# A change to a kernel

A Trainium2 kernel in raw Bass. Each change is traced through the code before it is run; then its result is given, and at the end why.

## The inputs

The reference program's inputs, by name, type and shape:

~~~text
L0_attn_x: float32 [16, 512, 128]
L0_attn_qkv_w: float32 [128, 128]
L0_attn_temp: float32 [16, 1]
L0_attn_out_w: float32 [128, 128]
L0_attn_out_b: float32 [128]
L0_ffn_W1: float32 [4, 128, 512]
L0_ffn_b1: float32 [4, 512]
L0_ffn_W2: float32 [4, 512, 128]
L0_ffn_b2: float32 [4, 128]
L0_ffn_Wg: float32 [128, 4]
L0_ffn_bg: float32 [4]
L1_attn_w_qkv: float32 [128, 384]
L1_attn_w_proj: float32 [128, 128]
L1_attn_b_proj: float32 [128]
L1_ffn_expert_sel: float32 [32, 128]
L1_ffn_keys: float32 [32, 128, 64]
L1_ffn_values: float32 [32, 64, 128]
~~~

## The kernel

This version passes the check below. Parts that the changes do not touch are left out, as marked.

~~~python
from contextlib import ExitStack
import numpy as np
import concourse.bass as bass
from concourse import mybir
ALU = mybir.AluOpType
ACT = mybir.ActivationFunctionType
AXX = mybir.AxisListType.X
F32 = mybir.dt.float32
F32R = mybir.dt.float32r
BF16 = mybir.dt.bfloat16
FP16 = mybir.dt.float16
P = 128
D = 128
BATCH, SEQ = 16, 512
BLK = SEQ // P
TILES = BATCH
PAIRS = TILES // 2
HEADS, HD = 16, 8
# ... lines 19 to 22 left out
PER1 = P // FF1
TOP1 = 4
LEAD = 3
BIG = 3.0e38
LN_EPS = 1e-5
GROUPS, HPG = 4, 4
# ... lines 29 to 35 stand in the diff
def token_constants():
    c = {}
    c["ident"] = np.eye(P, dtype=np.float32)
    s = np.zeros((P, E0, P), np.float32)
    for e in range(E0):
        s[e, e, :] = 1
    c["sel_expert"] = s.reshape(P, -1)
    s = np.zeros((P, FB1, P), np.float32)
    for part in range(3):
        for e in range(E1):
            s[part * E1 + e, e // PER1, (e % PER1) * FF1:(e % PER1 + 1) * FF1] = 1
# ... lines 47 to 82 left out
def macaron(nc, x_in, w, const, out):
    whole = ExitStack()
    with whole:
# ... lines 86 to 89 left out
        ps = whole.enter_context(nc.psum_tensor("ps", [P, 8, 512], F32))
        x = persistent("x", [P, TILES * BLK, D])
        ident = persistent("ident", [P, P])
# ... lines 93 to 120 left out
        first = early_sb("first", [P, BLK])
# ... lines 122 to 162 left out
        def ffn1_memory():
            with ExitStack() as own:
                def sb(name, shape, dt=F32):
                    return own.enter_context(nc.sbuf_tensor(name, shape, dt))
                m = dict(
# ... lines 168 to 170 left out
                    parts=sb("parts", [P, BLK, 3 * E1], BF16),
# ... lines 172 to 182 left out
        w_o = late_sb("w_o", [P, P])
# ... lines 184 to 188 left out
        qk_hl = [late_sb(f"qk_hl{b}", [P, 2, 2, SEQ], F32R) for b in range(2)]
        ident_r = late_sb("ident_r", [P, P], F32R)
        k_pad = late_sb("k_pad", [P, HEADS, SEQ], F32R)
        q_st = late_sb("q_st", [P, 2, SEQ], F32R)
        q_sh = late_sb("q_sh", [P, 2, SEQ], F32R)
        qmax = late_sb("qmax", [P, 2, HPG, BLK])
        shift = late_sb("shift", [P, 2, BLK, P], F32R)
        with ExitStack() as once_own:
            stage_l = [once_own.enter_context(nc.sbuf_tensor(f"stage_l{b}", [P, 2048], F32)) for b in range(2)]
        prob = late_sb("prob", [P, HP, BLK, SEQ])
        prob_lo = late_sb("prob_lo", [P, HP, BLK, SEQ], FP16)
        v32 = late_sb("v32", [P, BLK, D])
        vrest = late_sb("vrest", [P, 2, BLK, D])
        v_parts = [late_sb(f"v_parts{b}", [P, BLK, HEADS, VC], BF16) for b in range(2)]
        o_sum = late_sb("o_sum", [P, HPG * BLK, HD])
        o_rcp = late_sb("o_rcp", [P, HPG * BLK])
        o_all = late_sb("o_all", [P, BLK, D])
        oT = late_sb("oT", [P, SEQ])
# ... lines 207 to 212 left out
        def sig(ph, name):
            ph = KIND[ph]
            if (ph, name) not in signals:
                signals[ph, name] = sem(f"{name}_{ph}")
            return signals[ph, name]
        class Chain:
            def __init__(self, eng, s, per_tile):
                self.eng, self.s, self.per, self.n, self.t = eng, s, per_tile, 0, 0
            def tile(self, t):
                assert self.n in (0, self.per), (self.n, self.per, self.s)
                self.t, self.n = t, 0
            def step(self, ins):
                self.n += 1
                return ins.then_inc(self.s, 1)
            def settle(self):
                self.eng.wait_ge(self.s, self.t * self.per + self.n)
            def settle_alone(self):
                pass_wait(self.eng, self.s, self.t * self.per + self.n)
        passed = {}
        def pass_wait(eng, s, value):
            if eng not in passed:
                passed[eng] = sem(f"passed{len(passed)}")
            eng.wait_ge(s, value)
            eng.sem_inc(passed[eng], 1)
# ... lines 237 to 248 left out
        TR, SM = 0, 1
# ... lines 250 to 253 left out
        PASS1, PASS2, OB, MISC = 0, 2, 6, 7
        def prob_hi(s):
            return prob[:, s].bitcast(BF16).rearrange("p b (n two) -> p b n two", two=2)[:, :, :, 1]
        def wide(bank, rows=P, dt=F32):
            v = ps[0:rows, bank, :]
            return v if dt == F32 else v.bitcast(dt)
        def rows4(bank):
            return ps[:, bank, :].rearrange("p (b n) -> p b n", b=BLK)
# ... lines 262 to 265 left out
        def _(sp):
            xv = x_in.rearrange("t (p b) d -> p t b d", p=P)
            xs = x[:, :, :].rearrange("p (t b) d -> p t b d", b=BLK)
            sp.dma_start(ident[:], const["ident"]).then_inc(consts, 16)
# ... lines 270 to 274 left out
            for part in range(3):
                sp.dma_start(bias_f[E0 * part:E0 * part + E0, 0, :], views["b1"]).then_inc(consts, 16)
                sp.dma_start(bias_f[part:part + 1, 1, :], views["b2"]).then_inc(consts, 16)
# ... lines 278 to 291 left out
            for n, (dst, src) in enumerate([
# ... lines 293 to 295 left out
                sp.dma_start(dst, src).then_inc(sig(4, "tables"), 16)
# ... lines 297 to 301 left out
            with sp.Fori(0, TILES) as t:
                sp.wait_ge(sig(5, "x_done"), (t + TILES) * 4 + 4)
# ... lines 304 to 306 left out
        def _(pool):
# ... lines 308 to 313 left out
            def rstd_of(ph):
                def head(t, p):
                    ve = sig(ph, "var_eps")
                    pass_wait(pool, sig(ph, "meanvar"), t + 1)
                    pool.tensor_scalar(var_eps[:], meanvar[:, :, 1], LN_EPS, None, ALU.add).then_inc(ve, 1)
                    pool.wait_ge(ve, t + 1)
                    pool.tensor_tensor(rstd[:], var_eps[:], neg_half[:], ALU.pow).then_inc(sig(ph, "rstd"), 1)
                return head
            def low_parts(ph, m):
                def body(t, p, more):
                    for fb in range(FB1):
                        if fb in POOL_FB:
                            pool.wait_ge(sig(ph, "hi"), t * FB1 + fb + 1)
                            pool.tensor_tensor(m["lo"][:, fb % 4, :], m["m32"][:, fb % 4, :],
                                               m["hi"][:, fb % 4, :].bitcast(F32),
                                               ALU.subtract).then_inc(sig(ph, "lo_pool"), 1)
                        if fb == 0 and more:
                            rstd_of(ph)(t + 1, 1 - p)
                return body
            for ph in range(3):
# ... lines 334 to 337 left out
                with pool.Fori(FIRST[ph], FIRST[ph] + TILES) as t:
                    rstd_of(ph)(t, 0)
                barrier(pool, ph + 1)
            for ph in (3, 4, 5):
                if ph in FFN1_PH:
                    m = ffn1_mem
                    for b in range(2):
                        last = pool.memset(m["gateT"][b][:], 0.0)
                    last.then_inc(sig(ph, "zeroed"), 1)
                    over_tiles(pool, ph, rstd_of(ph), low_parts(ph, m))
                else:
                    pool.memset(shift[:].bitcast(F32), 0.0)
                    for b in range(2):
# ... lines 351 to 388 stand in the diff
        def _(act):
            def copy(o, i):
                return act.activation(o, i, ACT.Copy)
            def transposed(ph, t, p):
                act.wait_ge(sig(ph, "tr"), t + 1)
                copy(xnT[:], wide(TR)).then_inc(sig(ph, "xnT"), 1)
                copy(xnT_hl[p][:, 0, :], wide(TR)).then_inc(sig(ph, "x_hi"), 1)
            def ffn0(ph):
                def hot(t, p):
                    act.wait_ge(sig(ph, "hotT"), t + 1)
                    src = wide(SM, dt=BF16)[0:3 * E0, 512:1024]
                    copy(onehotT[p][0:3 * E0, :], src).then_inc(sig(ph, "onehotT"), 1)
# ... lines 401 to 405 left out
                def body(t, p, more):
                    for fb in range(FB0):
                        act.wait_ge(sig(ph, "h"), t * FB0 + fb + 1)
                        act.activation(g32[:, fb, :], wide(H0 + fb % 2), ACT.Gelu).then_inc(sig(ph, "gelu"), 1)
                        act.wait_ge(sig(ph, "gelu"), t * FB0 + fb + 1)
                        copy(g_hi[:, fb, :], g32[:, fb, :]).then_inc(sig(ph, "g_hi"), 1)
                        if fb == 1 and more:
                            transposed(ph, t + 1, 1 - p)
                    if more:
                        hot(t + 1, 1 - p)
                over_tiles(act, ph, head, body)
            def ffn1(ph):
# ... lines 418 to 433 left out
                def body(t, p, more):
# ... lines 435 to 450 left out
            def attention0():
# ... lines 452 to 465 left out
                def body(t, p, more):
                    second(t, p)
                    if more:
                        head(t + 1, 1 - p)
                over_tiles(act, ph, head, body)
# ... lines 471 to 489 stand in the diff
                    copy(xnT_hl[p][:, 0, :], wide(MISC)).then_inc(sig(ph, "x_hi"), 1)
                def head_b(t, p):
                    act.wait_ge(sig(ph, "v"), t + 1)
                    copy(v32[:], rows4(MISC)).then_inc(sig(ph, "v32"), 1)
                def exps(t, h):
                    s = h % HP
                    for half in range(2):
                        act.wait_ge(sig(ph, "st"), t * 2 * HEADS + 2 * h + half + 1)
                        b0 = PASS2 + 2 * half
                        act.activation(prob[:, s, 2 * half:2 * half + 2, :], ps[:, b0:b0 + 2, :], ACT.Exp,
                                       scale=SCALE).then_inc(sig(ph, "prob"), 1)
# ... lines 501 to 528 stand in the diff
            attention0()
            barrier(act, 2)
            ffn0(2)
            barrier(act, 3)
            ffn1(3)
            barrier(act, 4)
# ... lines 535 to 539 left out
        def _(dve):
            def copy(o, i):
                return dve.tensor_copy(o, i)
            def sub(o, a, b):
                return dve.tensor_tensor(o, a, b, ALU.subtract)
            once = Chain(dve, sem("dve_once"), 0)
            def unstage(n, pieces):
                cols = (staged + list(views["staged_late"]))[n][1]
                src = (stage[n % 2] if n < len(staged) else stage_l[n - len(staged)])[:, 0:cols]
# ... lines 549 to 554 left out
                dve.sem_inc(stage_free, 1)
# ... lines 556 to 562 left out
            def normalise(ph, t, part):
                if part == 0:
                    if ph > 0:
                        dve.wait_ge(sig(ph - 1, "x_done"), (t - FIRST[ph] + FIRST[ph - 1]) * 4 + 4)
# ... lines 567 to 569 left out
                    pass_wait(dve, sig(ph, "stats"), t + 1)
# ... lines 571 to 580 left out
            def x_low(ph, t, p):
                dve.wait_ge(sig(ph, "x_hi"), t + 1)
                sub(xnT_hl[p][:, 1, :], xnT[:], xnT_hl[p][:, 0, :].bitcast(F32)).then_inc(sig(ph, "x_lo"), 1)
# ... lines 584 to 614 left out
            dve.sem_inc(setup, 1)
            def ffn0(ph):
                rc = Chain(dve, sig(ph, "route_steps"), 8)
                ac = Chain(dve, sig(ph, "add_steps"), BLK * E0)
                def route(t, p):
# ... lines 620 to 643 left out
                    dve.sem_inc(sig(ph, "hot"), 1)
                def masked(t, p, e):
                    dve.wait_ge(sig(ph, "mask"), t * E0 + e + 1)
                    dve.tensor_tensor(x_masked[p][:, e], xnT_hl[p][:].bitcast(F32),
                                      wide(MASK + e % 2).unsqueeze(1).broadcast_to([P, 2, SEQ]),
                                      ALU.mult).then_inc(sig(ph, "x_masked"), 1)
                def g_low(t, fb):
                    dve.wait_ge(sig(ph, "g_hi"), t * FB0 + fb + 1)
                    sub(g_lo[:, fb], g32[:, fb], g_hi[:, fb].bitcast(F32)).then_inc(sig(ph, "g_lo"), 1)
                def add_y(t, p, tb):
# ... lines 654 to 662 left out
                    dve.sem_inc(sig(ph, "x_done"), 1)
# ... lines 664 to 672 left out
                def body(t, p, more):
# ... lines 674 to 694 left out
            def ffn1(ph):
                m = ffn1_mem
                rc = Chain(dve, sig(ph, "route_steps"), 11)
                def top(t, p):
# ... lines 699 to 718 left out
                    cur = m["gate"][:]
                    for part in range(3):
                        to = m["parts"][:, :, E1 * part:E1 * part + E1]
                        rc.step(copy(to, cur))
                        rc.settle()
                        if part < 2:
                            rc.step(sub(m["rest"][:, part], cur, to))
                            rc.settle()
                            cur = m["rest"][:, part]
                    dve.sem_inc(sig(ph, "gates"), 1)
                def low(t, fb):
                    if fb not in POOL_FB:
                        dve.wait_ge(sig(ph, "hi"), t * FB1 + fb + 1)
                        sub(m["lo"][:, fb % 4], m["m32"][:, fb % 4], m["hi"][:, fb % 4].bitcast(F32))\
                            .then_inc(sig(ph, "lo_dve"), 1)
# ... lines 734 to 738 left out
                def body(t, p, more):
                    n, q = t + 1, 1 - p
                    for fb in range(FB1):
                        dve.wait_ge(sig(ph, "relu"), t * FB1 + fb + 1)
                        dve.tensor_tensor(m["m32"][:, fb % 4], m["relu"][:, fb % 4], wide(G1 + fb % 2),
                                          ALU.mult).then_inc(sig(ph, "m"), 1)
# ... lines 745 to 756 left out
                    dve.scalar_tensor_tensor(out=x_tile(ph, t), in0=rows4(TR), scalar=0.5, in1=x_tile(ph, t),
                                             op0=ALU.mult, op1=ALU.add).then_inc(sig(ph, "x_done"), 4)
                over_tiles(dve, ph, head, body)
            def attention0():
# ... lines 761 to 763 left out
                def head(t, p):
# ... lines 765 to 775 left out
                    dve.sem_inc(sig(ph, "norm_ind"), 1)
# ... lines 777 to 791 left out
                    dve.sem_inc(sig(ph, "pi"), 1)
                def body(t, p, more):
# ... lines 794 to 809 left out
                    dve.scalar_tensor_tensor(out=outT[:], in0=w32[p][:], scalar=dots[:, 1:2], in1=pi_rows[:],
                                             op0=ALU.mult, op1=ALU.mult).then_inc(sig(ph, "outT"), 1)
# ... lines 812 to 819 left out
                    dve.sem_inc(sig(ph, "x_done"), 4)
                over_tiles(dve, ph, head, body)
            def attention1():
# ... lines 823 to 826 left out
                def rotary(t, p, i):
                    if i == 0:
                        rp.tile(t)
                    dve.wait_ge(sig(ph, "qk"), t * 4 + i + 1)
                    dve.tensor_tensor(rope[:, i % 2], wide(MISC), (cos_t, sin_t)[i % 2][:],
                                      ALU.mult).then_inc(sig(ph, "qk_read"), 1)
                    if i % 2:
                        dve.wait_ge(sig(ph, "qk_read"), t * 4 + i + 1)
                        rp.step(dve.tensor_tensor(rope[:, 2], rope[:, 0], rope[:, 1], ALU.add))
                        rp.settle()
                        rp.step(copy(qk_hl[p][:, i // 2, 0], rope[:, 2]))
                        rp.settle()
                        rp.step(sub(qk_hl[p][:, i // 2, 1], rope[:, 2], qk_hl[p][:, i // 2, 0].bitcast(F32)))
                        rp.settle()
                        dve.sem_inc(sig(ph, "qk_hl"), 1)
                def maxima(t, g, j):
                    for b in range(BLK):
# ... lines 844 to 859 stand in the diff
                    dve.wait_ge(sig(ph, "pv"), (t * GROUPS + g + 1) * HPG)
                    o = ps[:, OB, 0:HPG * BLK * VC].rearrange("p (n c) -> p n c", c=VC)
                    oc.step(dve.tensor_reduce(o_sum[:], o[:, :, 0:3 * HD].rearrange("p n (k d) -> p n d k", k=3),
                                              AXX, ALU.add))
                    oc.step(dve.reciprocal(o_rcp[:], o[:, :, 3 * HD]))
                    oc.settle()
                    dve.sem_inc(sig(ph, "o_read"), 1)
                    to = o_all[:].rearrange("p b (h d) -> p h b d", d=HD)[:, HPG * g:HPG * g + HPG]
                    src = o_sum[:].rearrange("p (j b) d -> p j b d", j=HPG)
                    rcp = o_rcp[:].rearrange("p (j b) -> p j b", j=HPG)
                    for j in range(HPG):
                        last = dve.tensor_tensor(to[:, j], src[:, j],
                                                 rcp[:, j].unsqueeze(2).broadcast_to([P, BLK, HD]), ALU.mult)
                    oc.step(last)
                    oc.settle()
                    if g == GROUPS - 1:
                        dve.sem_inc(sig(ph, "o_all"), 1)
                def head(t, p):
                    normalise(ph, t, 0)
                    normalise(ph, t, 1)
# ... lines 880 to 908 stand in the diff
                    xc.settle()
                    xc.step(dve.tensor_tensor(x_tile(ph, t), x_tile(ph, t),
# ... lines 911 to 916 stand in the diff
            unstage(4, (keys_hl[:, 0], keys_hl[:, 1]))
            unstage(5, (flat(vals_hl[:, 0]), flat(vals_hl[:, 1])))
            barrier(dve, 1)
            dve.wait_ge(sig(1, "zeroed"), 1)
            attention0()
# ... lines 922 to 935 left out
            dve.sem_inc(sig(4, "weights"), 1)
# ... lines 937 to 941 left out
        def _(pe):
# ... lines 943 to 946 left out
            def transpose_in(ph, t, bank):
                pe.wait_ge(sig(ph, "xn"), t + 1)
                for b in range(BLK):
                    last = pe.transpose(rows4(bank)[:, b], xn[:, b], ident[:])
                last.then_inc(sig(ph, "tr"), 1)
            def route(ph, t, weights, n):
                pe.wait_ge(sig(ph, "xnT"), t + 1)
                for b in range(BLK):
                    dst = ps[:, SM, b * E0:b * E0 + E0] if n == E0 else rows4(SM)[:, b, 0:n]
                    last = pe.matmul(dst, xnT[:, b * P:b * P + P], weights, start=True, stop=True)
                last.then_inc(sig(ph, "lg"), 1)
            def ffn0(ph):
                def hotT(t):
                    pe.wait_ge(sig(ph, "hot"), t + 1)
                    dst = wide(SM, dt=BF16)[0:3 * E0, 512:1024]
# ... lines 962 to 971 left out
                def up(t, p, fb):
                    dst = wide(H0 + fb % 2)
# ... lines 974 to 983 left out
                def down(t, tb):
                    dst = wide(Y0 + tb % 2)
                    if tb >= 2:
                        pe.wait_ge(sig(ph, "x_done"), t * BLK + tb - 1)
# ... lines 988 to 1005 left out
                def body(t, p, more):
# ... lines 1007 to 1023 left out
            def ffn1(ph):
# ... lines 1025 to 1041 left out
                def down(t, fb):
                    k = sum(f in POOL_FB for f in range(fb + 1))
                    if fb in POOL_FB:
                        pe.wait_ge(sig(ph, "lo_pool"), t * len(POOL_FB) + k)
                    else:
                        pe.wait_ge(sig(ph, "lo_dve"), t * (FB1 - len(POOL_FB)) + fb + 1 - k)
# ... lines 1048 to 1060 left out
                def body(t, p, more):
# ... lines 1062 to 1082 left out
            def attention0():
# ... lines 1084 to 1094 left out
                def body(t, p, more):
                    pe.wait_ge(sig(ph, "pi"), t + 1)
                    for b in range(BLK):
                        last = pe.transpose(rows4(PT)[:, b], pi[p][:, b], ident[:])
                    last.then_inc(sig(ph, "piT"), 1)
                    pe.wait_ge(sig(ph, "piT_sb"), t + 1)
                    pe.matmul(wide(PR), head_rows[:], piT[:], start=True, stop=True)\
                      .then_inc(sig(ph, "pi_rows"), 1)
                    if more:
                        head(t + 1, 1 - p)
                    pe.wait_ge(sig(ph, "outT"), t + 1)
                    for b in range(BLK):
                        last = pe.matmul(rows4(YA)[:, b], outT[:, b * P:b * P + P], qkv_f[:, 1],
                                         start=True, stop=True)
                    last.then_inc(sig(ph, "y"), 1)
                over_tiles(pe, ph, head, body)
            def attention1():
                ph = 4
                def queries(t, g, p, name):
                    s = stack_sel[:, g]
                    pe.matmul(wide(MISC), s[:, 0], qk_hl[p][:, 0, 0], start=True, stop=False)
                    last = pe.matmul(wide(MISC), s[:, 1], qk_hl[p][:, 0, 1], start=False, stop=True)
                    if name == "qsh":
                        for b in range(BLK):
# ... lines 1119 to 1156 stand in the diff
                    if h == 0:
                        pe.wait_ge(sig(ph, "v_parts"), t + 1)
                    hi = prob_hi(s)
                    for qb in range(BLK):
                        o0 = ((h % HPG) * BLK + qb) * VC
                        dst = ps[:, OB, o0:o0 + VC]
                        c = slice(qb * P, qb * P + P)
                        for kb in range(BLK):
                            v = v_parts[p][:, kb, h]
                            pe.matmul(dst, hi[:, kb, c], v, start=(kb == 0), stop=False)
                            last = pe.matmul(dst, prob_lo[:, s, kb, c], v, start=False, stop=(kb == BLK - 1))
                    last.then_inc(sig(ph, "pv"), 1)
                def head_v(t, p):
                    pe.wait_ge(sig(ph, "x_hi"), t + 1)
                    for b in range(BLK):
                        last = pe.matmul(rows4(MISC)[:, b], xnT[:, b * P:b * P + P], w_v[:], start=True,
                                         stop=True)
                    last.then_inc(sig(ph, "v"), 1)
# ... lines 1175 to 1236 stand in the diff
            ffn0(0)
            barrier(pe, 1)
            attention0()
            barrier(pe, 2)
            ffn0(2)
            barrier(pe, 3)
# ... lines 1243 to 1295 left out
~~~

## The check

Each version is built for the chip and then run in the instruction-level simulator with its race detector on. The run must end, and the outputs must be finite and agree with the reference within bounds. A version can fail by a data race, a semaphore race, a deadlock, NaN or inf, wrong values, a read of memory that it has not written, or a refusal by the build. The simulator fills memory that was never written with NaN and refuses most reads of bytes that still belong to an earlier tile.

## Change 1, to the kernel above

~~~diff
--- before.py
+++ after.py
@@ -29,7 +29,9 @@
 VC = 3 * HD + 1
 SCALE = HD ** -0.5
 POOL_FB = (2, 5, 8, 11, 14)
-POOL_H = (3, 6, 9, 12, 15)
+POOL_KB = 2
+AHEAD = 5
+EARLY = 3
 FIRST = (0, 0, TILES, 0, 0, TILES)
 KIND = (0, 1, 0, 3, 4, 3)
 HP = 2
@@ -351,38 +353,46 @@
                         pool.memset(v_parts[b][:, :, :, VC - 1:VC], 1.0)
                     pool.memset(k_pad[:].bitcast(F32), 0.0).then_inc(sig(4, "zeroed"), 1)
                     vc = Chain(pool, sig(4, "v_steps"), 5)
+                    def value_part(t, p, i):
+                        parts = v_parts[p]
+                        src = v32[:].rearrange("p b (h d) -> p b h d", d=HD)
+                        rest = [vrest[:, k].rearrange("p b (h d) -> p b h d", d=HD) for k in range(2)]
+                        if i == 0:
+                            vc.tile(t)
+                            pass_wait(pool, sig(4, "v32"), t + 1)
+                        part, cur = i // 2, [src, rest[0], rest[1]][i // 2]
+                        for b in range(BLK):
+                            to = parts[:, b, :, HD * part:HD * part + HD]
+                            if i % 2 == 0:
+                                last = pool.tensor_copy(to, cur[:, b])
+                            else:
+                                last = pool.tensor_tensor(rest[part][:, b], cur[:, b], to, ALU.subtract)
+                        vc.step(last)
+                        vc.settle_alone()
+                        if i == 4:
+                            pool.sem_inc(sig(4, "v_parts"), 1)
+                    def step4(t, p, h, more):
+                        n, q = t + 1, 1 - p
+                        if h == 3 and more:
+                            rstd_of(4)(n, q)
+                        pool.wait_ge(sig(4, "prob"), t * 2 * HEADS + 2 * h + 2)
+                        s, kb = h % HP, slice(BLK - POOL_KB, BLK)
+                        pool.tensor_tensor(prob_lo[:, s, kb], prob[:, s, kb], prob_hi(s)[:, kb],
+                                           ALU.subtract).then_inc(sig(4, "lo_pool"), 1)
+                        if 6 <= h < 11 and more:
+                            value_part(n, q, h - 6)
                     def head4(t, p):
                         rstd_of(4)(t, p)
-                        vp = v_parts[p][:].rearrange("p b h c -> p b h c")
-                        src = v32[:].rearrange("p b (h d) -> p b h d", d=HD)
-                        r = [vrest[:, i].rearrange("p b (h d) -> p b h d", d=HD) for i in range(2)]
-                        vc.tile(t)
-                        pass_wait(pool, sig(4, "v32"), t + 1)
-                        for part in range(3):
-                            cur = [src, r[0], r[1]][part]
-                            for b in range(BLK):
-                                last = pool.tensor_copy(vp[:, b, :, HD * part:HD * part + HD], cur[:, b])
-                            vc.step(last)
-                            vc.settle()
-                            if part < 2:
-                                for b in range(BLK):
-                                    last = pool.tensor_tensor(r[part][:, b], cur[:, b],
-                                                              vp[:, b, :, HD * part:HD * part + HD],
-                                                              ALU.subtract)
-                                vc.step(last)
-                                vc.settle_alone()
-                        pool.sem_inc(sig(4, "v_parts"), 1)
-                    def low4(t, h):
-                        pool.wait_ge(sig(4, "prob"), t * 2 * HEADS + 2 * h + 2)
-                        s = h % HP
-                        pool.tensor_tensor(prob_lo[:, s], prob[:, s],
-                                           prob_hi(s), ALU.subtract).then_inc(sig(4, "lo_pool"), 1)
+                        for i in range(5):
+                            value_part(t, p, i)
+                        for h in range(EARLY):
+                            step4(t, p, h, True)
                     def body4(t, p, more):
-                        for h in range(HEADS):
-                            if h in POOL_H:
-                                low4(t, h)
-                            if h == 1 and more:
-                                head4(t + 1, 1 - p)
+                        for h in range(EARLY, HEADS):
+                            step4(t, p, h, more)
+                        if more:
+                            for h in range(EARLY):
+                                step4(t + 1, 1 - p, h, True)
                     over_tiles(pool, 4, head4, body4)
                 barrier(pool, ph + 1)
         @block.scalar
@@ -471,19 +481,16 @@
             def attention1():
                 ph = 4
                 one_row = small[:, 10:11]
-                def queries(t, g, dst, name, n):
-                    act.wait_ge(sig(ph, name), n)
+                def queries(t, g, dst, name):
+                    act.wait_ge(sig(ph, name), t * GROUPS + g + 1)
                     copy(dst, wide(MISC)).then_inc(sig(ph, name + "_sb"), 1)
-                def prep(t, g):
+                def key_pads(t, g):
                     act.wait_ge(sig(ph, "ks"), t * GROUPS + g + 1)
                     for j in range(HPG):
                         r = slice(32 * j, 32 * j + 32)
                         last = act.activation(k_pad[r, HPG * g + j, :], ps[r, MISC, :], ACT.Identity,
                                               bias=one_row[r])
                     last.then_inc(sig(ph, "k_pad"), 1)
-                    queries(t, g, q_st[:, g % 2, :], "qs", t * GROUPS + g + 1)
-                def shifted(t, g):
-                    queries(t, g, q_sh[:, g % 2, :], "qsh", t * GROUPS + g + 1)
                 def head_a(t, p):
                     act.wait_ge(sig(ph, "tr"), t + 1)
                     copy(xnT[:], wide(MISC)).then_inc(sig(ph, "xnT"), 1)
@@ -501,28 +508,58 @@
                 def project(t):
                     act.wait_ge(sig(ph, "oT"), t + 1)
                     copy(oT[:], wide(MISC)).then_inc(sig(ph, "oT_sb"), 1)
+                def step(t, p, h, more, before=None):
+                    n, q = t + 1, 1 - p
+                    exps(t, h)
+                    if h == 0:
+                        key_pads(t, 2)
+                    if h == 1:
+                        queries(t, 2, q_st[:, 0, :], "qs")
+                        if before is not None:
+                            project(before)
+                    if h == 3:
+                        queries(t, 1, q_sh[:, 1, :], "qsh")
+                    if h == 4:
+                        key_pads(t, 3)
+                        if more:
+                            head_a(n, q)
+                    if h == 5:
+                        queries(t, 3, q_st[:, 1, :], "qs")
+                        if more:
+                            head_b(n, q)
+                    if h == 7:
+                        queries(t, 2, q_sh[:, 0, :], "qsh")
+                    if h == 9 and more:
+                        key_pads(n, 0)
+                    if h == 10 and more:
+                        queries(n, 0, q_st[:, 0, :], "qs")
+                    if h == 11:
+                        queries(t, 3, q_sh[:, 1, :], "qsh")
+                    if h == 12 and more:
+                        key_pads(n, 1)
+                    if h == 13 and more:
+                        queries(n, 1, q_st[:, 1, :], "qs")
+                    if h == 15 and more:
+                        queries(n, 0, q_sh[:, 0, :], "qsh")
                 def head(t, p):
                     head_a(t, p)
                     head_b(t, p)
                     act.wait_ge(sig(ph, "zeroed"), 1)
-                    prep(t, 0)
-                    shifted(t, 0)
-                    prep(t, 1)
+                    key_pads(t, 0)
+                    queries(t, 0, q_st[:, 0, :], "qs")
+                    key_pads(t, 1)
+                    queries(t, 1, q_st[:, 1, :], "qs")
+                    queries(t, 0, q_sh[:, 0, :], "qsh")
+                    for h in range(EARLY):
+                        step(t, p, h, True)
                 def body(t, p, more):
-                    for g in range(GROUPS):
-                        for j in range(HPG):
-                            exps(t, HPG * g + j)
-                            if g == 0 and j == 0 and more:
-                                head_a(t + 1, 1 - p)
-                            if g == 0 and j == 3 and more:
-                                head_b(t + 1, 1 - p)
-                        ng = g + 1
-                        if ng < GROUPS or more:
-                            shifted(t + ng // GROUPS, ng % GROUPS)
-                        ng = g + 2
-                        if ng < GROUPS or more:
-                            prep(t + ng // GROUPS, ng % GROUPS)
-                    project(t)
+                    for h in range(EARLY, HEADS):
+                        step(t, p, h, more)
+                    if more:
+                        for h in range(EARLY):
+                            step(t + 1, 1 - p, h, True, before=t)
+                    else:
+                        project(t)
                 over_tiles(act, ph, head, body)
             ffn0(0)
             barrier(act, 1)
@@ -844,16 +881,15 @@
                         dve.wait_ge(sig(ph, "s1"), (t * GROUPS + g) * 16 + 4 * j + b + 1)
                         dve.tensor_reduce(qmax[:, g % 2, j, b:b + 1], wide(PASS1 + b % 2), AXX,
                                           ALU.max).then_inc(sig(ph, "qmax"), 1)
-                    if j == HPG - 1:
-                        dve.wait_ge(sig(ph, "qmax"), (t * GROUPS + g + 1) * 16)
-                        to = shift[:, g % 2].rearrange("p b (j r) -> p b j r", r=32)[:, :, :, 3 * HD]
-                        dve.tensor_scalar(to, qmax[:, g % 2].rearrange("p j b -> p b j"), -1.0, None,
-                                          ALU.mult).then_inc(sig(ph, "shift"), 1)
+                def minus_max(t, g):
+                    dve.wait_ge(sig(ph, "qmax"), (t * GROUPS + g + 1) * 16)
+                    to = shift[:, g % 2].rearrange("p b (j r) -> p b j r", r=32)[:, :, :, 3 * HD]
+                    dve.tensor_scalar(to, qmax[:, g % 2].rearrange("p j b -> p b j"), -1.0, None,
+                                      ALU.mult).then_inc(sig(ph, "shift"), 1)
                 def low(t, h):
-                    if h not in POOL_H:
-                        dve.wait_ge(sig(ph, "prob"), t * 2 * HEADS + 2 * h + 2)
-                        s = h % HP
-                        sub(prob_lo[:, s], prob[:, s], prob_hi(s)).then_inc(sig(ph, "lo_dve"), 1)
+                    dve.wait_ge(sig(ph, "prob"), t * 2 * HEADS + 2 * h + 2)
+                    s, kb = h % HP, slice(0, BLK - POOL_KB)
+                    sub(prob_lo[:, s, kb], prob[:, s, kb], prob_hi(s)[:, kb]).then_inc(sig(ph, "lo_dve"), 1)
                 def output(t, g):
                     if g == 0:
                         oc.tile(t)
@@ -880,29 +916,13 @@
                     x_low(ph, t, p)
                     for i in range(4):
                         rotary(t, p, i)
-                    for j in range(HPG):
-                        maxima(t, 0, j)
-                def body(t, p, more):
-                    n, q = t + 1, 1 - p
-                    for g in range(GROUPS):
-                        for j in range(HPG):
-                            h = HPG * g + j
-                            if g == 0 and j == 0 and more:
-                                normalise(ph, n, 0)
-                                normalise(ph, n, 1)
-                            if h >= 1:
-                                low(t, h - 1)
-                            ng = g + 1
-                            if ng < GROUPS or more:
-                                maxima(t + ng // GROUPS, ng % GROUPS, j)
-                            if g == 0 and j == 2 and more:
-                                x_low(ph, n, q)
-                            if g == 1 and more:
-                                rotary(n, q, j)
-                            if j == 0 and g >= 1:
-                                output(t, g - 1)
-                    low(t, HEADS - 1)
-                    output(t, GROUPS - 1)
+                    for h in range(AHEAD):
+                        maxima(t, h // HPG, h % HPG)
+                        if h == HPG - 1:
+                            minus_max(t, 0)
+                    for h in range(EARLY):
+                        step(t, p, h, True)
+                def add_projected(t):
                     xc.tile(t)
                     dve.wait_ge(sig(ph, "y"), t + 1)
                     xc.step(dve.tensor_tensor(x_tile(ph, t), x_tile(ph, t), rows4(MISC), ALU.add))
@@ -911,6 +931,47 @@
                                               out_b1[:].unsqueeze(1).broadcast_to([P, BLK, D]), ALU.add))
                     xc.settle()
                     dve.sem_inc(sig(ph, "x_done"), 4)
+                def step(t, p, h, more, before=None):
+                    n, q = t + 1, 1 - p
+                    if h == 3 and more:
+                        normalise(ph, n, 0)
+                    if h == 4 and more:
+                        normalise(ph, n, 1)
+                    if h >= 1:
+                        low(t, h - 1)
+                    elif before is not None:
+                        low(before, HEADS - 1)
+                    if h == 6 and more:
+                        rotary(n, q, 0)
+                    if h == 8 and more:
+                        rotary(n, q, 3)
+                    ahead = h + AHEAD
+                    if ahead < HEADS or more:
+                        maxima(t + ahead // HEADS, ahead % HEADS // HPG, ahead % HPG)
+                    if h % HPG == 0 and h > 0:
+                        output(t, h // HPG - 1)
+                    if h == 0 and before is not None:
+                        output(before, GROUPS - 1)
+                    if h == 2 and before is not None:
+                        add_projected(before)
+                    if ahead % HPG == HPG - 1 and (ahead < HEADS or more):
+                        minus_max(t + ahead // HEADS, ahead % HEADS // HPG)
+                    if h == 5 and more:
+                        x_low(ph, n, q)
+                    if h == 6 and more:
+                        rotary(n, q, 1)
+                    if h == 7 and more:
+                        rotary(n, q, 2)
+                def body(t, p, more):
+                    for h in range(EARLY, HEADS):
+                        step(t, p, h, more)
+                    if more:
+                        for h in range(EARLY):
+                            step(t + 1, 1 - p, h, True, before=t)
+                    else:
+                        low(t, HEADS - 1)
+                        output(t, GROUPS - 1)
+                        add_projected(t)
                 over_tiles(dve, ph, head, body)
             ffn0(0)
             unstage(3, (flat(sel_gate[:]),))
@@ -1119,38 +1180,30 @@
                             last = pe.matmul(rows4(MISC)[:, b], shift[:, g % 2, b], ident_r[:], start=False,
                                              stop=True, skip_group_check=True)
                     last.then_inc(sig(ph, name), 1)
-                def prep(t, g, p):
+                def keys(t, g, p):
                     s = stack_sel[:, g]
                     pe.matmul(wide(MISC), s[:, 2], qk_hl[p][:, 1, 0], start=True, stop=False)
                     pe.matmul(wide(MISC), s[:, 3], qk_hl[p][:, 1, 1], start=False, stop=True)\
                       .then_inc(sig(ph, "ks"), 1)
-                    pe.wait_ge(sig(ph, "k_pad"), t * GROUPS + g + 1)
-                    queries(t, g, p, "qs")
-                    pe.wait_ge(sig(ph, "qs_sb"), t * GROUPS + g + 1)
-                def shifted(t, g, p):
-                    pe.wait_ge(sig(ph, "shift"), t * GROUPS + g + 1)
-                    queries(t, g, p, "qsh")
-                    pe.wait_ge(sig(ph, "qsh_sb"), t * GROUPS + g + 1)
                 def pass1(t, g, j):
                     for b in range(BLK):
                         if 4 * j + b >= 2:
                             pe.wait_ge(sig(ph, "qmax"), (t * GROUPS + g) * 16 + 4 * j + b - 1)
                         pe.matmul(wide(PASS1 + b % 2), q_st[:, g % 2, b * P:b * P + P], k_pad[:, HPG * g + j],
                                   start=True, stop=True).then_inc(sig(ph, "s1"), 1)
-                def pass2(t, h):
-                    for b in range(BLK):
-                        if b % 2 == 0 and h > 0:
+                def pass2(t, h, first=False):
+                    if h % HPG == 0:
+                        pe.wait_ge(sig(ph, "qsh_sb"), t * GROUPS + h // HPG + 1)
+                    for b in range(BLK):
+                        if b % 2 == 0 and not first:
                             pe.wait_ge(sig(ph, "prob"), t * 2 * HEADS + 2 * h - 1 + b // 2)
                         last = pe.matmul(wide(PASS2 + b), k_pad[:, h, b * P:b * P + P],
                                          q_sh[:, (h // HPG) % 2], start=True, stop=True)
                         if b % 2:
                             last.then_inc(sig(ph, "st"), 1)
                 def values(t, h, p):
-                    k = sum(f in POOL_H for f in range(h + 1))
-                    if h in POOL_H:
-                        pe.wait_ge(sig(ph, "lo_pool"), t * len(POOL_H) + k)
-                    else:
-                        pe.wait_ge(sig(ph, "lo_dve"), t * (HEADS - len(POOL_H)) + h + 1 - k)
+                    pe.wait_ge(sig(ph, "lo_pool"), t * HEADS + h + 1)
+                    pe.wait_ge(sig(ph, "lo_dve"), t * HEADS + h + 1)
                     g, s = h // HPG, h % HP
                     if h % HPG == 0 and g > 0:
                         pe.wait_ge(sig(ph, "o_read"), t * GROUPS + g)
@@ -1175,62 +1228,144 @@
                 def head_qk(t, p, i):
                     if i == 0:
                         pe.wait_ge(sig(ph, "x_lo"), t + 1)
-                        pe.wait_ge(sig(ph, "v32"), t + 1)
-                    else:
-                        pe.wait_ge(sig(ph, "qk_read"), t * 4 + i)
                     three(wide(MISC), w_qk[:, i, 0], w_qk[:, i, 1], xnT_hl[p][:, 0], xnT_hl[p][:, 1])\
                         .then_inc(sig(ph, "qk"), 1)
+                def bank_read(name, count):
+                    pe.wait_ge(sig(ph, name), count)
+                def attended(t):
+                    pe.wait_ge(sig(ph, "o_all"), t + 1)
+                    for b in range(BLK):
+                        last = pe.transpose(rows4(MISC)[:, b], o_all[:, b], ident[:])
+                    last.then_inc(sig(ph, "oT"), 1)
+                def project(t):
+                    pe.wait_ge(sig(ph, "oT_sb"), t + 1)
+                    for b in range(BLK):
+                        last = pe.matmul(rows4(MISC)[:, b], oT[:, b * P:b * P + P], w_o[:], start=True,
+                                         stop=True)
+                    last.then_inc(sig(ph, "y"), 1)
+                def shifted(t, g, p):
+                    pe.wait_ge(sig(ph, "shift"), t * GROUPS + g + 1)
+                    queries(t, g, p, "qsh")
+                def small_work(t, p, h, more, before):
+                    n, q, g4 = t + 1, 1 - p, t * GROUPS
+                    if h == 0:
+                        bank_read("qsh_sb", g4 + 1)
+                        keys(t, 2, p)
+                    if h == 1:
+                        bank_read("k_pad", g4 + 3)
+                        queries(t, 2, p, "qs")
+                    if h == 3:
+                        bank_read("qs_sb", g4 + 3)
+                        shifted(t, 1, p)
+                    if h == 4:
+                        bank_read("qsh_sb", g4 + 2)
+                        keys(t, 3, p)
+                    if h == 5:
+                        if more:
+                            bank_read("x_hi", n + 1)
+                        else:
+                            bank_read("k_pad", g4 + 4)
+                        queries(t, 3, p, "qs")
+                    if h == 6 and more:
+                        bank_read("v32", n + 1)
+                        head_qk(n, q, 0)
+                    if h == 7:
+                        if more:
+                            bank_read("qk_read", n * 4 + 2)
+                        else:
+                            bank_read("qs_sb", g4 + 4)
+                        shifted(t, 2, p)
+                    if h == 8 and more:
+                        bank_read("qk_read", n * 4 + 3)
+                        head_qk(n, q, 3)
+                    if h == 9 and more:
+                        pe.wait_ge(sig(ph, "qk_hl"), 2 * n + 2)
+                        keys(n, 0, q)
+                    if h == 10 and more:
+                        bank_read("k_pad", n * GROUPS + 1)
+                        queries(n, 0, q, "qs")
+                    if h == 11:
+                        if more:
+                            bank_read("qs_sb", n * GROUPS + 1)
+                        else:
+                            bank_read("qsh_sb", g4 + 3)
+                        shifted(t, 3, p)
+                    if h == 12 and more:
+                        bank_read("qsh_sb", g4 + 4)
+                        keys(n, 1, q)
+                    if h == 13 and more:
+                        bank_read("k_pad", n * GROUPS + 2)
+                        queries(n, 1, q, "qs")
+                    if h == 15 and more:
+                        bank_read("qs_sb", n * GROUPS + 2)
+                        shifted(n, 0, q)
+                def late_work(t, p, h, more, before):
+                    n, q, g4 = t + 1, 1 - p, t * GROUPS
+                    if h == 1 and before is not None:
+                        bank_read("qs_sb", g4 + 3)
+                        attended(before)
+                    if h == 2 and before is not None:
+                        project(before)
+                    if h == 4 and more:
+                        bank_read("k_pad", g4 + 4)
+                        transpose_in(ph, n, MISC)
+                    if h == 5 and more:
+                        bank_read("qs_sb", g4 + 4)
+                        head_v(n, q)
+                    if h == 6 and more:
+                        bank_read("qk_read", n * 4 + 1)
+                        head_qk(n, q, 1)
+                    if h == 7 and more:
+                        bank_read("qsh_sb", g4 + 3)
+                        head_qk(n, q, 2)
+                def step(t, p, h, more, before=None):
+                    pass2(t, h, first=(h == 0 and before is None))
+                    small_work(t, p, h, more, before)
+                    ahead = h + AHEAD
+                    if ahead < HEADS:
+                        pass1(t, ahead // HPG, ahead % HPG)
+                    elif more:
+                        ahead -= HEADS
+                        pass1(t + 1, ahead // HPG, ahead % HPG)
+                    if h > 0:
+                        values(t, h - 1, p)
+                    elif before is not None:
+                        values(before, HEADS - 1, 1 - p)
+                    late_work(t, p, h, more, before)
                 def head(t, p):
                     pe.wait_ge(sig(ph, "weights"), 1)
                     transpose_in(ph, t, MISC)
                     head_v(t, p)
-                    for i in range(4):
+                    bank_read("v32", t + 1)
+                    head_qk(t, p, 0)
+                    for i in range(1, 4):
+                        bank_read("qk_read", t * 4 + i)
                         head_qk(t, p, i)
                     pe.wait_ge(sig(ph, "qk_hl"), 2 * t + 2)
-                    prep(t, 0, p)
-                    for j in range(HPG):
-                        pass1(t, 0, j)
-                    shifted(t, 0, p)
-                    prep(t, 1, p)
+                    for g in range(2):
+                        if g == 1:
+                            bank_read("qs_sb", t * GROUPS + 1)
+                        keys(t, g, p)
+                        bank_read("k_pad", t * GROUPS + g + 1)
+                        queries(t, g, p, "qs")
+                    bank_read("qs_sb", t * GROUPS + 2)
+                    for h in range(AHEAD):
+                        if h == HPG:
+                            shifted(t, 0, p)
+                        pass1(t, h // HPG, h % HPG)
+                    pe.wait_ge(sig(ph, "qsh_sb"), t * GROUPS + 1)
+                    for h in range(EARLY):
+                        step(t, p, h, True)
                 def body(t, p, more):
-                    n, q = t + 1, 1 - p
-                    for g in range(GROUPS):
-                        ng = g + 1
-                        for j in range(HPG):
-                            h = HPG * g + j
-                            pass2(t, h)
-                            if ng < GROUPS or more:
-                                pass1(t + ng // GROUPS, ng % GROUPS, j)
-                            if g == 0 and j == 0 and more:
-                                transpose_in(ph, n, MISC)
-                            if g == 0 and j == 3 and more:
-                                head_v(n, q)
-                            if g == 1 and more:
-                                head_qk(n, q, j)
-                            if h > 0:
-                                values(t, h - 1, p)
-                        if ng < GROUPS or more:
-                            if g == 0 and more:
-                                pe.wait_ge(sig(ph, "v32"), n + 1)
-                            if g == 1 and more:
-                                pe.wait_ge(sig(ph, "qk_read"), n * 4 + 4)
-                            shifted(t + ng // GROUPS, ng % GROUPS, q if ng == GROUPS else p)
-                        ng = g + 2
-                        if ng < GROUPS or more:
-                            if ng == GROUPS:
-                                pe.wait_ge(sig(ph, "qk_hl"), 2 * n + 2)
-                            prep(t + ng // GROUPS, ng % GROUPS, q if ng >= GROUPS else p)
-                    values(t, HEADS - 1, p)
-                    pe.wait_ge(sig(ph, "o_all"), t + 1)
-                    for b in range(BLK):
-                        last = pe.transpose(rows4(MISC)[:, b], o_all[:, b], ident[:])
-                    last.then_inc(sig(ph, "oT"), 1)
-                    pe.wait_ge(sig(ph, "oT_sb"), t + 1)
-                    for b in range(BLK):
-                        last = pe.matmul(rows4(MISC)[:, b], oT[:, b * P:b * P + P], w_o[:], start=True,
-                                         stop=True)
-                    last.then_inc(sig(ph, "y"), 1)
-                    pe.wait_ge(sig(ph, "x_done"), 4 * t + 4)
+                    for h in range(EARLY, HEADS):
+                        step(t, p, h, more)
+                    if more:
+                        for h in range(EARLY):
+                            step(t + 1, 1 - p, h, True, before=t)
+                    else:
+                        values(t, HEADS - 1, p)
+                        attended(t)
+                        project(t)
                 over_tiles(pe, ph, head, body)
             pe.wait_ge(consts, 16 * 16)
             pe.wait_ge(setup, 3)
~~~

### Trace

1. The diff in order.
- Constants: `POOL_H` goes; `POOL_KB = 2`, `AHEAD = 5`, `EARLY = 3` arrive.
- Pool: the value split becomes five `value_part` pieces on `v_parts`, `vrest`, `v32`. `step4` subtracts key blocks 2 and 3 of every head into `prob_lo` and counts `lo_pool`.
- ACT: `prep`/`shifted` become `key_pads` and `queries`, placed by head in `step`, with `project(before)` in the next tile.
- DVE: `minus_max` is split from `maxima`, `low` takes blocks 0 and 1, and `step` carries `output(before, 3)` and `add_projected(before)`.
- PE: the MISC (bank 7) writes are spread over heads, most with a `bank_read` wait. `pass1` runs 5 heads ahead, `values` waits on both low counts, and the closing `x_done` wait goes.

2. Constants and split. Pool has `slice(2, 4)` and DVE `slice(0, 2)`, so together they cover the four blocks that `values` reads. Each counts one per head. For t=1, h=0 PE waits for 17 on both, and 16 heads of tile 0 come first, so the counts match. The operands stay in SBUF, so Pool is legal.

3. `prob` slots, HP=2. Could `exps(t,2)` overwrite slot 0 before it is used? ACT waits `st` for head 2. PE issues `pass2(2)` after `values(t,0)` in step 1, which waited on both low counts. The Trainium skill states that matmuls start and complete in program order, so `st` implies the reads ended. Across tiles, `pass2(n,1)` follows `values(before,15)` of step 0. The same chain protects `prob_lo`.

4. Value pieces. Pieces 0 to 4 run at h=6..10, each settled before the next, so `rest[0]` is complete before it is read. v32 for n comes from ACT step 5, before Pool h=6. `v_parts[q]` was last read by `values(t-1,15)` in PE step 0 of tile t, and Pool at h=6 has waited for head 6's `prob`. The next v32 write follows a PE step that has waited on later `lo_pool` counts. Five steps match `Chain(..., 5)`. Lines 237 to 248, after `pass_wait`, are left out.

5. MISC through a middle tile, as writer then protecting wait:
- h=0 `keys(t,2)`: `qsh_sb` g4+1, the read of the previous step 15's write.
- h=1 `queries` qs 2: `k_pad` g4+3. Late `attended(before)`: `qs_sb` g4+3.
- h=2 late `project`: `oT_sb`.
- h=4 `keys(t,3)`: `qsh_sb` g4+2. Late transpose: `k_pad` g4+4.
- h=5 qs 3: `x_hi`, counted after both ACT reads. Late `head_v`: `qs_sb` g4+4.
- h=6: `v32`, then `qk_read` 4n+1.
- h=7: `qk_read` 4n+2, then `qsh_sb` g4+3.
- h=8: `qk_read` 4n+3. h=9: `qk_hl` 2n+2.
- h=10 to 15: `k_pad`, `qs_sb`, `qsh_sb` g4+4, `k_pad`, `qs_sb`.
The ACT list takes the same order. h=3 remains.

6. At h=3, `bank_read("qs_sb", g4 + 3)` names an older reader, while the last MISC write is y of `before`, read by DVE. Does `shifted(t,1)` overwrite y? It also waits `shift` for t*4+2, incremented by `minus_max(t,1)`. DVE issues that in step 2, since 2+5=7 and 7%4=3. In `step` the line `add_projected(before)` stands before `minus_max`, and its first add is followed by a settle before the next add. So the shift increment can only follow the y read. This also replaces the removed `x_done` wait.

7. OB across tiles. `values` waits on `o_read` only for g > 0, so `values(t,0)` has no direct wait for `output(before,3)`. It does wait `lo_dve` t*16+1. DVE step 0 runs `low(before,15)` and then `output(before,3)`, which settles after both OB reads; step 1 then runs `low(t,0)`. That count therefore closes the collision. `o_all` is next written by `output(t,0)` after `pv` of PE step 4, later than the transposes of step 1.

8. PASS1 banks. `pass1` of a new group has no `qmax` wait for its first two blocks. Groups start at ahead=8, 12, 16, 20, i.e. h=3, 7, 11, 15, and each of those steps runs `shifted` of the preceding group first. The `shift` count follows all 16 of that group's reductions. The head does it at `h == HPG`.

9. `q_st`, `q_sh`, `k_pad`. Group 2 rewrites `q_st[0]` at h=1 and group 0's pass1 ended before; group 3 at h=5, with group 1 ended at h=2; next 0 at h=10, group 2 ended at h=6; next 1 at h=13, group 3 ended at h=10. Pass1 of group 3 at h=7 has `qs_sb` g4+4 from late h=5, or directly in the last tile. `q_sh[0]` is rewritten at h=7 and h=15, after heads 0..3 and 8..11. Next-tile `k_pad` heads 0..3 are written at h=9 and 4..7 at h=12, both after their pass2. `shift` slots are rewritten only after later `s1` counts, behind the PE read.

10. Is there a wait cycle? PE step 6 waits `x_lo` from DVE step 5. DVE step 6 does `low(5)`, then rotary 0, whose `qk` PE issues before `pass1(11)`; rotary 1 follows `maxima(11)`, and its qk is late work after `values(5)`. At step 8, rotary 3 precedes `maxima(13)`, as qk 3 precedes `pass1(13)`. Pool at h=3 waits `meanvar` from the start of DVE step 3; DVE step 4 waits `rstd`, issued by Pool before its head 3 subtraction. At step 2, y follows `values(t,1)`, whose low part DVE issued first. Nothing circles.

11. First and last trips. The head passes `first=True` only to the very first pass2; at a later tile's h=0 the wait is the previous tile's count 31, then 32. In the last tile, steps 0..2 were run by the tile before. h=5, 7 and 11 use `k_pad`, `qs_sb`, `qsh_sb` g4+3. The tail's `attended` follows pass2(12)'s `qsh_sb` g4+4. `oc` keeps the old tile until the next `output(t,0)`, so the delayed settle has the right base. A barrier follows the phase.

12. Weighing: no fault remains. The riskiest new access is `shifted(t,1)` on the bank holding y, closed by `add_projected(before)` preceding `minus_max` on DVE. What is left is unseen code, such as `over_tiles`. The forecast is a pass.

Verdict before the run: it passes the check (chance of passing: 84 in 100).

### Result

The version passed the check.

## Why change 1 passed

A near version failed with a data race:

~~~text
PsumBankConflict: PSUM bank conflict (core 0): DVE READ(ps) and the earlier PE WRITE(ps) both use PSUM bank 0, partitions 0-31, and nothing orders them: the earlier instruction is PE instruction #6253 and engine DVE is only synchronized with PE instructions through #6251.
Prior Instruction I-9248 :  PE Matmult out=[dt.float32@ps_set:[[4096, 128], [1, 512]]] in=[dt.float32r@k_pad_set+2048:[[8192, 128], [1, 512]], dt.float32r@q_st_set+512:[[1024, 128], [1, 128]]] start_tensor_calc=True stop_tensor_calc=True tile_size=(128, 128) tile_position=(0, 0)  update:S[s1_4]++1
[cut]
~~~

From that version to this one:

~~~diff
--- before.py
+++ after.py
@@ -1351,6 +1351,7 @@
                     bank_read("qs_sb", t * GROUPS + 2)
                     for h in range(AHEAD):
+                        if h == HPG:
+                            shifted(t, 0, p)
                         pass1(t, h // HPG, h % HPG)
-                    shifted(t, 0, p)
                     pe.wait_ge(sig(ph, "qsh_sb"), t * GROUPS + 1)
                     for h in range(EARLY):
~~~

The tightest place is the change of head group in PSUM banks 0 and 1. In `pass1`, the line `if 4 * j + b >= 2` skips the `qmax` wait for the first two blocks of every group. Something else must show that DVE has read the previous group's last two blocks.

In `head`, five heads run ahead, so head 4 opens group 1. The line that keeps it right is `if h == HPG:` with `shifted(t, 0, p)` before that `pass1`. `shifted` waits `shift` for `t * GROUPS + 1`, and `minus_max(t, 0)` raises it only after `qmax` has reached 16, all the group's reads.

The near version ran `shifted` after the loop. Its message names a PE write of bank 0 from `k_pad_set+2048` and `q_st_set+512`: 2048 is head 4 times 512, and 512 is slot 1, block 0. That is group 1's unguarded first block. The DVE reader is likely the `maxima` reduction of head 3, block 2, the last bank 0 read of group 0.

The rule is in the message, that nothing orders the two uses of one bank, and in the PSUM page, which makes two engines on the same bank and quadrant at once a collision. In `step`, `small_work` runs `shifted` before `pass1` at h=3, 7, 11 and 15.

The trace in hindsight. The forecast was right. Step 8 decided it: it saw that `pass1` has no `qmax` wait for two blocks, recounted ahead=8, 12, 16, 20 at h=3, 7, 11, 15, and closed the head with "The head does it at `h == HPG`", the very lines the near version lacks.



Step 12 ranked bank 7 at h=3 as riskiest; step 6 closes that with `add_projected(before)` ahead of `minus_max`, while the near version shows the head's bank 0 was the edge.

Steps 4 and 12 admit resting on left-out lines, and step 10 also uses `normalise`, partly left out. The pass settles these doubts for the simulator only; no chip run is shown.

To carry over. When a PSUM producer is made to run ahead across group boundaries and its first writes in a group carry no wait of their own, check in the prologue as well as the loop that a wait on the previous group's last reads comes before them.
